# A change to a kernel

A Trainium2 kernel in raw Bass. Each change is traced through the code before it is run; then its result is given, and at the end why.

## The inputs

From the reference program:

~~~python
kernel_name = 'mk_gnn_resnorm_d2_gnn_r8_6564ee'
_drawn_inputs = setup_inputs
def setup_inputs(seed: int=0):
    np.random.seed(seed)
    _w = jnp.asarray
    def _rec_inputs():
        import jax
        import jax.numpy as jnp
        _gk = jax.random.key(seed)
        x = -0.000202 + 1 * jax.random.normal(jax.random.fold_in(_gk, 1), (12500, 256), jnp.float32)
        src = jax.random.randint(jax.random.fold_in(_gk, 2), (200000,), 0, 12500, jnp.int32)
        dst = jax.random.randint(jax.random.fold_in(_gk, 3), (200000,), 0, 12500, jnp.int32)
        _o = jnp.argsort(dst, stable=True)
        src = src[_o]
        dst = dst[_o]
        return (x, src, dst)
    x, src, dst = _rec_inputs()
    def _L0_gnn_setup():
        import jax, jax.numpy as jnp
        import numpy as np
        N_NODES = 3125
        N_EDGES = 50000
        D = 256
        key = jax.random.key(seed)
        k1, k2, k3, k4, k5 = jax.random.split(key, 5)
        feat = jax.random.normal(k1, (N_NODES, D), dtype=jnp.float32)
        src = jax.random.randint(k2, (N_EDGES,), 0, N_NODES, dtype=jnp.int32)
        dst = jax.random.randint(k3, (N_EDGES,), 0, N_NODES, dtype=jnp.int32)
        a = float(np.sqrt(6.0 / (D + D)))
        W1 = jax.random.uniform(k4, (D, D), minval=-a, maxval=a, dtype=jnp.float32)
        W2 = jax.random.uniform(k5, (D, D), minval=-a, maxval=a, dtype=jnp.float32)
        b = jnp.zeros((D,), dtype=jnp.float32)
        return {'feat': feat, 'W1': W1, 'W2': W2, 'b': b, 'src': src, 'dst': dst}
    _L0_gnn_all = _L0_gnn_setup()
    _L0_gnn_in = {k: v for k, v in _L0_gnn_all.items() if k in ('W1', 'W2', 'b')}
    del _L0_gnn_all
    def _L1_gnn_setup():
        import jax, jax.numpy as jnp
        import numpy as np
        N_NODES = 12500
        N_EDGES = 200000
        IN_DIM = 256
        OUT_DIM = 256
        key = jax.random.key(seed)
        k1, k2, k3 = jax.random.split(key, 3)
        x = jax.random.normal(k1, (N_NODES, IN_DIM), dtype=jnp.float32)
        limit = 0.1 * np.sqrt(6.0 / (IN_DIM + OUT_DIM))
        W = jax.random.uniform(k2, (OUT_DIM, IN_DIM), dtype=jnp.float32, minval=-limit, maxval=limit)
        b = jnp.zeros((OUT_DIM,), dtype=jnp.float32)
        edge_index = jax.random.randint(k3, (2, N_EDGES), 0, N_NODES, dtype=jnp.int64)
        return {'x': x, 'W': W, 'b': b, 'edge_index': edge_index}
    _L1_gnn_all = _L1_gnn_setup()
    _L1_gnn_in = {k: v for k, v in _L1_gnn_all.items() if k in ('W', 'b')}
    del _L1_gnn_all
    return {'x': x, 'src': src, 'dst': dst, 'L0_gnn_W1': _L0_gnn_in['W1'], 'L0_gnn_W2': _L0_gnn_in['W2'], 'L0_gnn_b': _L0_gnn_in['b'], 'L1_gnn_W': _L1_gnn_in['W'], 'L1_gnn_b': _L1_gnn_in['b']}
def setup_inputs(seed=0):
    import zlib
    import numpy as np
    out = dict(_drawn_inputs(seed))
    spreads = {'L0_gnn_b': (0.0, 0.8), 'L1_gnn_b': (0.0, 0.1)}
    factors = {'L0_gnn_W2': 3.893}
    for name, (base, spread) in spreads.items():
        noise = np.random.default_rng([zlib.crc32(name.encode()), seed]).standard_normal(out[name].shape)
        drawn = base * np.exp(spread * noise) if base else spread * noise
        out[name] = jnp.asarray(drawn.astype(out[name].dtype))
    for name, factor in factors.items():
        out[name] = (out[name] * factor).astype(out[name].dtype)
    return out
~~~

## The kernel

This version passes the check below. Parts that the changes do not touch are left out, as marked.

~~~python
import concourse.bass as bass
from concourse import mybir
from contextlib import ExitStack
F32, BF16, I32 = mybir.dt.float32, mybir.dt.bfloat16, mybir.dt.int32
ALU = mybir.AluOpType
ACT = mybir.ActivationFunctionType
AX = mybir.AxisListType
P = 128
D = 256
KF = D // P
NODES = 12500
EDGES = 200000
NW = -(-NODES // P)
NPAD = NW * P
LAST_ROWS = NODES - (NW - 1) * P
ROUNDS = NW // 2
U = 32
TILES = ROUNDS * U
GT = 8
GR = U // GT
GROUPS = TILES // GT
DW = D + 1
PITCH = 264
ACC_W = NW + 1
BLOCKS = -(-TILES // P)
FULL_TILES = EDGES // P
LAST_EDGES = EDGES - FULL_TILES * P
LAST_BLOCK_TILES = TILES - (BLOCKS - 1) * P
PAD_SRC = NPAD - 1
PAD_DST = NODES
HB = 16
PAIR = 2
# ... lines 33 to 35 left out
SRC_BATCHES = (TILES - STEP_TILES) // HB
SPANS = 8
HI = NW
GPB = P // GT
# ... lines 40 to 45 stand in the diff
QT = U // 4
FINAL = -(-EDGES // P) - (ROUNDS - 1) * U
X_CHUNKS = [(w, min(w + 14, NW)) for w in range(-8, NW, 14)]
X_CHUNKS[0] = (0, X_CHUNKS[0][1])
# ... lines 50 to 61 stand in the diff
        def sb(name, shape, dt=F32):
            return ctx.enter_context(nc.sbuf_tensor(name, shape, dt))
        def sem(name):
            return ctx.enter_context(nc.semaphore(name))
        big = sb("big", [P, ACC_W * DW])
        acc = big[:, :].rearrange("p (w f) -> p w f", w=ACC_W)
        x_all = big[:, 0:NW * D].rearrange("p (w f) -> p w f", w=NW)
        ring = sb("ring", [P, U, PITCH])
        ring_flat = ring[:, :, :].rearrange("p u f -> p (u f)")
        nat = [ring_flat[:, n * BLOCKS * P:(n + 1) * BLOCKS * P] for n in range(2)]
        nat_i = [ring_flat[:, (2 + n) * BLOCKS * P:(3 + n) * BLOCKS * P].bitcast(I32) for n in range(2)]
        src_col = sb("src_col", [P, TILES + U], I32)
# ... lines 74 to 82 stand in the diff
            "p (h a n c) -> p h a n c", h=2, a=HB // PAIR, c=PAIR)
        dst_hot = hot_space
        digit_t = hot_space[:, :, :, :].rearrange("p b t n -> p (b t n)")[:, 0:TILES].bitcast(I32)
        lo_hot = [hot[:, n, :, 0:P, :] for n in range(2)]
        hi_hot = [hot[:, n, :, P:P + HI, :] for n in range(2)]
        steps = dst_rel[:, :].bitcast(BF16)[:, 0:3 * SB * (P + HI)].rearrange("p (n t j) -> p n t j", n=3, t=SB)
        halves = sb("halves", [P, 2, 2, D])
        step_digits = halves[:, :, :, :].rearrange("p s h f -> p (s h f)")[:, 0:2 * STEP_TILES].rearrange(
            "p (d t) -> p d t", d=2)
        idx = sb("idx", [P, U], I32)
        ident = sb("ident", [P, P])
# ... lines 94 to 98 left out
        lane = sb("lane", [P, 1])
# ... lines 100 to 103 left out
        floor_i = sb("floor_i", [BLOCKS, GPB], I32)
        floor_late = sb("floor_late", [BLOCKS, GPB // GR, GR - LAST_K - 1], I32)
        floor_f = sb("floor_f", [BLOCKS, GPB])
        gmin_i = sb("gmin_i", [BLOCKS, GPB], I32)
        bad = sb("bad", [BLOCKS, 4])
        flag = sb("flag", [1, 1], I32)
        base_row = sb("base_row", [1, BLOCKS * GPB], I32)
        block_row = sb("block_row", [1, BLOCKS * GPB], I32)
        base_row_f = sb("base_row_f", [1, BLOCKS * GPB])
# ... lines 113 to 118 stand in the diff
        w2_s = sb("w2_s", [P, KF, D])
        wt_s = sb("wt_s", [P, KF, D])
        b0_s = sb("b0_s", [P, D])
        b1_s = sb("b1_s", [P, D])
        x_t = [sb(f"x_t{n}", [P, D]) for n in range(2)]
# ... lines 124 to 133 stand in the diff
        mv = sb("mv", [P, 2, 2])
        banks = ctx.enter_context(nc.psum_tensor("banks", [P, 8, 512], F32))
        def group_sum(buf):
            return banks[:, buf, 0:DW]
        hist = banks[:, 4, 0:HI]
        step_sums = banks[:, 3, 0:HI]
        turned = [banks[:, 4 + s, :] for s in range(2)]
        project = [banks[:, 6, s * D:(s + 1) * D] for s in range(2)]
        lane_row = banks[:, 7, 0:P]
# ... lines 143 to 146 left out
        x_loaded = sem("x_loaded")
# ... lines 148 to 162 left out
        w_turned = sem("w_turned")
# ... lines 164 to 168 left out
        steps_used = sem("steps_used")
        step_diffs_made = sem("step_diffs_made")
        counts_whole = sem("counts_whole")
# ... lines 172 to 182 stand in the diff
        acc_zeroed_act = sem("acc_zeroed_act")
        acc_zeroed = sem("acc_zeroed")
        idx_ready = sem("idx_ready")
        rows_in = [sem(f"rows_in{u}") for u in range(U)]
# ... lines 187 to 226 left out
        def _(sp):
# ... lines 228 to 230 left out
            for n, edges in enumerate((src, dst)):
                whole = (BLOCKS - 1) * P
                v = nat_i[n].rearrange("p (b e) -> p b e", b=BLOCKS)
                sp.dma_start(v[:, 0:BLOCKS - 1, :],
                             edges[0:whole * P].rearrange("(b p e) -> p b e", p=P, e=P)).then_inc(edges_loaded[n], 16)
                sp.dma_start(v[0:FULL_TILES - whole, BLOCKS - 1, :],
# ... lines 237 to 242 stand in the diff
            sp.dma_start(x_all[0:LAST_ROWS, NW - 1, :], x[(NW - 1) * P:NODES, :]).then_inc(x_loaded, 16)
            sp.dma_start(w1_s[:, :, :], w1.rearrange("(k p) n -> p k n", p=P)).then_inc(weights_loaded, 16)
            sp.dma_start(w2_s[:, :, :], w2.rearrange("(k p) n -> p k n", p=P)).then_inc(weights_loaded, 16)
            sp.dma_start(wl_s[0].rearrange("p a b -> p (a b)"), wl[0:P, :]).then_inc(weights_loaded, 16)
# ... lines 247 to 262 stand in the diff
                    sp.dma_start(x_t[s][:, :], rows).then_inc(x_in[s], 16)
                elif isinstance(w, int) and w == NW - 1:
                    sp.dma_start(x_t[s][0:LAST_ROWS, :], x[w * P:NODES, :]).then_inc(x_in[s], 16)
                else:
                    sp.dma_start(x_t[s][:, :], x[bass.ds(w * P, P), :]).then_inc(x_in[s], 16)
            def store(layer, m, w, s):
                sp.wait_ge(out_ready[s], node_no(layer, m) + 1)
                if layer == 0:
                    sp.dma_start(table[1][bass.ds(w * P, P), :], out_t[s][:, :]).then_inc(stored[s], 16)
                elif isinstance(w, int) and w == NW - 1:
                    sp.dma_start(out[w * P:NODES, :], out_t[s][0:LAST_ROWS, :]).then_inc(stored[s], 16)
                else:
                    sp.dma_start(out[bass.ds(w * P, P), :], out_t[s][:, :]).then_inc(stored[s], 16)
# ... lines 276 to 281 left out
            def layer_end(layer):
                for s in range(2):
                    sp.wait_ge(stored[s], 16 * ((layer + 1) * ROUNDS + 1))
                if layer == 0:
                    sp.sem_inc(table1_whole, 1)
            def sum_rows(layer, s, w):
                sp.dma_start(sums_t[:, s, :], sums_dram[layer][bass.ds(w * P, P), :]).then_inc(sums_in, 16)
# ... lines 289 to 295 left out
            def gather_by_hand(layer, j, half):
# ... lines 297 to 299 left out
                for first in range(half * P // 2, (half + 1) * P // 2, HAND_REGS):
                    sp.load(hand_regs, hand_idx[0:1, first:first + HAND_REGS])
                    for k in range(HAND_REGS):
                        row = sp.snap(hand_regs[k], min_val=0, max_val=NODES - 1)
                        sp.dma_start(hand[first + k:first + k + 1, :],
                                     table[layer][bass.ds(row, 1), :]).then_inc(hand_rows_in, 16)
            def hand_to_ring(layer, j):
                sp.wait_ge(hand_rows_in, 16 * P * (hand_no(layer, j) + 1))
                sp.wait_ge(groups_done, group_no(layer, 2 * j + 1, GR - 1) + 1)
                sp.dma_start(ring[:, HAND_U, 0:D], hand[:, :]).then_inc(hand_in_ring, 16)
# ... lines 310 to 344 left out
            with sp.Else():
                sp.wait_ge(acc_zeroed, 1)
                for n in range(2):
                    sp.dma_start(sums_dram[n][0:NPAD, :].rearrange("(p w) f -> p (w f)", p=P),
                                 big[:, 0:NW * DW]).then_inc(sums_zeroed, 16)
                    sp.dma_start(sums_dram[n][NPAD:NPAD + P, :], zeros[:, :]).then_inc(sums_zeroed, 16)
                for layer in range(2):
                    sp.wait_ge(tile_over, (layer + 1) * TILES + 1)
# ... lines 353 to 367 left out
        def _(g):
# ... lines 369 to 372 left out
            nc.gpsimd.iota(floor_i[:, :], pattern=[[2 * P, GPB // GR], [0, GR]], base=-2 * P,
                           channel_multiplier=2 * P * (GPB // GR)).then_inc(consts_made, 1)
            nc.gpsimd.iota(floor_late[:, :, :], pattern=[[2 * P, GPB // GR], [0, GR - LAST_K - 1]], base=0,
                           channel_multiplier=2 * P * (GPB // GR)).then_inc(consts_made, 1)
            nc.gpsimd.iota(dump_row[:, :], pattern=[[0, 1]], base=DUMP, channel_multiplier=1,
                           allow_small_or_imprecise_dtypes=True).then_inc(consts_made, 1)
            nc.gpsimd.memset(ident[:, :], 0.0).then_inc(consts_made, 1)
# ... lines 380 to 387 left out
            nc.gpsimd.affine_select(out=ident[:, :], in_=ident[:, :], compare_op=ALU.not_equal, fill=1.0, base=0,
# ... lines 389 to 393 left out
                nc.gpsimd.affine_select(out=between[:, :], in_=between[:, :], compare_op=ALU.not_equal, fill=value,
                                        base=offset, pattern=[[-1, P]], channel_multiplier=1).then_inc(consts_made, 1)
            def gather_quarter(layer, i, q, end=U):
# ... lines 397 to 417 stand in the diff
            disordered = g.value_load(flag[0:1, 0:1], min_val=0, max_val=1)
            with g.If(disordered == 0):
                for layer in range(2):
# ... lines 421 to 425 left out
                    with g.Fori(0, HAND_PAIRS) as j:
                        for q in range(4):
                            gather_quarter(layer, 2 * j + 1, q)
                        for q in range(4):
                            gather_quarter(layer, 2 * j + 2, q, HAND_U)
                    for q in range(4):
                        gather_quarter(layer, ROUNDS - 2, q)
                    for q in range(4):
                        gather_quarter(layer, ROUNDS - 1, q, FINAL)
            with g.Else():
# ... lines 436 to 443 stand in the diff
                        g.wait_ge(table1_whole, 1)
                    with g.Fori(0, TILES) as t:
                        g.wait_ge(one_idx_ready, layer * TILES + t + 1)
                        g.sem_inc(gather_turn, 1)
                        g.indirect_dma_start(ring[:, 0, 0:D], None, table[layer],
                                             bass.IndirectOffsetOnAxis(ap=idx[:, 0:1], axis=0)).then_inc(row_in, 16)
                        g.wait_ge(comb_ready, layer * TILES + t + 1)
                        g.sem_inc(gather_turn, 1)
                        g.indirect_dma_start(sums_dram[layer],
                                             bass.IndirectOffsetOnAxis(ap=idx[:, 1:2], axis=0), ring[:, 1, 0:DW], None,
                                             compute_op=ALU.add).then_inc(row_added, 16)
                        g.wait_ge(row_added, 16 * (layer * TILES + t + 1))
                        g.sem_inc(tile_over, 1)
        @block.scalar
        def _(act):
            for n in range(2):
                act.wait_ge(edges_turned, 1 + n)
                cols = banks[:, 4 * n:4 * n + 4, :].rearrange("p a b -> p (a b)")[:, 0:TILES]
                nc.scalar.copy((src_col[:, 0:TILES], dst_col[:, :])[n], cols).then_inc(edges_in_cols, 1)
# ... lines 463 to 465 left out
            nc.scalar.copy(idx[:, :], src_col[:, 0:U]).then_inc(idx_ready, 4)
            def step_batch(n, third):
                act.wait_ge(steps_used, n + 1)
                act.sem_inc(act_turn, 1)
                for t in range(SB):
                    for digit, (first, size) in enumerate(((0, P), (P, HI))):
                        last = nc.scalar.activation(steps[:, third, t, first:first + size], columns[:, 0:size], ACT.Sign,
                                                    bias=step_digits[:, digit, bass.ds(n * SB + t, 1)], scale=-1.0)
                last.then_inc(steps_made, 1)
            act.wait_ge(step_digits_made, 1)
            with act.Fori(0, STEP_BATCHES // 3) as b:
                for third in range(3):
# ... lines 478 to 485 stand in the diff
                    last = nc.scalar.activation(x_all[:, w, :], x_all[:, w, :], ACT.Copy, scale=r[:, w:w + 1])
                last.then_inc(x_scaled_act, 1)
            act.wait_ge(w_turned, 1)
            nc.scalar.copy(wt_s[:, :, :], banks[:, 0, :].rearrange("p (k o) -> p k o", k=KF)).then_inc(w_copied, 1)
            for c, (first, end) in enumerate(X_CHUNKS):
                if c % 2 == 1:
                    act.wait_ge(table_stored[c], 16)
                    whole = big[:, first * D:end * D].rearrange("p (w f) -> p w f", f=D)
                    last = nc.scalar.copy(whole, zeros[:, 0:D].unsqueeze(1).to_broadcast([P, end - first, D]))
            last.then_inc(acc_zeroed_act, 1)
            def refill(layer, i, q):
                act.wait_ge(groups_done, group_no(layer, i, q) + 1)
                act.sem_inc(act_turn, 1)
                nc.scalar.copy(idx[:, q * QT:(q + 1) * QT],
                               src_col[:, bass.ds(i * U + U + q * QT, QT)]).then_inc(idx_ready, 1)
            def clear_sums(m):
                act.wait_ge(mixed, 2 * m + 2)
                act.sem_inc(act_turn, 1)
                nc.scalar.copy(acc[:, bass.ds(2 * m, 2), :],
                               zeros[:, :].unsqueeze(1).to_broadcast([P, 2, DW])).then_inc(acc_zeroed, 1)
            def take_sums(m, sums):
                act.sem_inc(act_turn, 1)
                nc.scalar.copy(halves[:, :, 0, :], sums[:, :, 0:D]).then_inc(sums_taken, 1)
            def take_turned(layer, m):
                parts = 2 if layer == 0 else 1
                for s in range(2):
# ... lines 512 to 515 left out
                    nc.scalar.copy(a_t[s][:, 0:parts, :, :].rearrange("p h k n -> p (h k n)"),
                                   turned[s][:, 0:parts * D]).then_inc(a_ready[s], 1)
# ... lines 518 to 523 left out
            def round_(layer, i, finish):
                for q in range(4):
                    if finish and q == LAST_K + 1:
                        if layer == 0:
                            clear_sums(i - 1)
                        else:
                            act.wait_ge(groups_added, group_no(layer, i, LAST_K + 1) + SUMS)
                            take_sums(i - 1, acc[:, bass.ds(2 * i - 2, 2), :])
                        take_turned(layer, i - 1)
# ... lines 533 to 545 stand in the diff
                        act.wait_ge(groups_added, 2 * GROUPS + SUMS)
                        take_sums(ROUNDS - 1, acc[:, NW - 2:NW, :])
                    take_turned(layer, ROUNDS - 1)
                    roots(layer, ROUNDS - 1)
            with act.Else():
                for layer in range(2):
                    with act.Fori(0, TILES) as t:
                        act.wait_ge(tile_over, layer * TILES + t + 1)
                        act.sem_inc(act_turn, 1)
                        nc.scalar.copy(idx[:, 0:1], src_col[:, bass.ds(t, 1)]).then_inc(one_idx_ready, 1)
                    with act.Fori(0, ROUNDS) as m:
# ... lines 557 to 562 left out
        def _(v):
            def ordered():
                v.drain()
            def hot_batch(n, batch, half):
                v.wait_ge(hot_used, n + 1)
                for digit, hots, size in ((src_lo, lo_hot, P), (src_hi, hi_hot, HI)):
                    vals = digit[:, bass.ds(batch * HB, HB)].rearrange("p (a c) -> p a c", c=PAIR)
                    shape = [P, HB // PAIR, size, PAIR]
                    last = nc.vector.tensor_tensor(hots[half], vals.unsqueeze(2).to_broadcast(shape),
                                                   count_to[:, 0:size, :].unsqueeze(1).to_broadcast(shape), ALU.is_equal)
                last.then_inc(hot_made, 1)
# ... lines 574 to 577 left out
            nc.vector.memset(x_all[:, NW - 1, :], 0.0).then_inc(x_padded, 1)
# ... lines 579 to 583 left out
            nc.vector.tensor_reduce(bounds[:, 0, :], by_tile, AX.X, ALU.min)
            nc.vector.tensor_reduce(bounds[:, 1, :], by_tile, AX.X, ALU.max).then_inc(bounds_made, 1)
            v.wait_ge(edges_in_cols, 1)
            nc.vector.tensor_scalar(digit_t, src_col[:, 0:TILES], P - 1, None, ALU.bitwise_and)
            ordered()
            nc.vector.tensor_copy(src_lo[:, :], digit_t)
# ... lines 590 to 596 stand in the diff
                                               ALU.subtract)
            last.then_inc(step_digits_made, 1)
            v.wait_ge(consts_made, 17)
            hot_batch(0, 0, 0)
            hot_batch(1, 1, 1)
            with v.Fori(1, SRC_BATCHES // 2) as b:
# ... lines 603 to 605 left out
            for n, to in enumerate((gmin, gmax)):
                from_tiles = banks[0:BLOCKS, n, 0:P].rearrange("b (j t) -> b j t", t=GT)
                last = nc.vector.tensor_reduce(to[:, :], from_tiles, AX.X, (ALU.min, ALU.max)[n])
            last.then_inc(bounds_read, 1)
# ... lines 610 to 615 left out
            nc.vector.tensor_tensor(step_rows[1][:, 0:1], step_sums[:, 0:1], step_rows[0][:, HI - 1:HI],
                                    ALU.add).then_inc(step_diffs_made, 1)
# ... lines 618 to 620 left out
            nc.vector.reciprocal(r[:, :], root[:, :]).then_inc(r_made, 1)
            ordered()
            v.wait_ge(x_loaded, 32)
            for c, (first, end) in enumerate(X_CHUNKS):
                for w in range(first, end - (end - first) * 2 // 5):
                    nc.vector.tensor_scalar(x_all[:, w, :], x_all[:, w, :], r[:, w:w + 1], None, ALU.mult)
# ... lines 627 to 632 stand in the diff
                                  floor_late[:, :, :])
            ordered()
            nc.vector.tensor_tensor(gmax[:, :], gmax[:, :], gmin[:, :], ALU.subtract)
# ... lines 636 to 642 left out
            nc.vector.tensor_reduce(bad[:, 0:1], gmax[:, :], AX.X, ALU.max).then_inc(bad_counted, 1)
            v.wait_ge(bad_summed, 1)
            nc.vector.tensor_scalar(flag[:, :], banks[0:1, 2, 0:1], 0.0, None, ALU.is_gt).then_inc(flag_made, 1)
# ... lines 646 to 652 left out
            nc.vector.tensor_copy(digit_t, dst_col[:, :])
            ordered()
            nc.vector.tensor_scalar(digit_t, digit_t, P - 1, None, ALU.bitwise_and)
            ordered()
            nc.vector.tensor_copy(dst_rel[:, 0:TILES], digit_t)
            ordered()
            nc.vector.tensor_copy(dst_rel[:, TILES:TILES + AHEAD * GT], dst_rel[:, 0:AHEAD * GT])
            nc.vector.memset(ring[:, :, D:DW], 1.0).then_inc(ring_ones, 1)
            v.wait_ge(bases_spread, 1)
            for n, keep in enumerate((ALU.is_le, ALU.is_gt)):
# ... lines 663 to 679 stand in the diff
                    v.wait_ge(table_stored[c], 16)
                    nc.vector.memset(big[:, first * D:end * D], 0.0)
            for g in range(AHEAD):
                group_hot(g * GT, g, raw=True)
            def load_block(i, k):
                return v.value_load(block_row[0:1, bass.ds(i * GR + k, 1)], min_val=0, max_val=NW - 1)
            def add_group(layer, i, k, block):
                v.wait_ge(groups_done, group_no(layer, i, k) + 1)
                for n in range(2):
                    here = big[:, bass.ds((block + n) * DW, DW)]
                    last = nc.vector.scalar_tensor_tensor(here, group_sum(k), here_mask[:, n, bass.ds(i * GR + k, 1)],
                                                          here, ALU.mult, ALU.add)
                last.then_inc(groups_added, 1)
            def mix(m, sums):
                two = bass.ds(2 * m, 2)
                nc.vector.scalar_tensor_tensor(pair[0], sums[:, :, D], 0.0, r[:, two], ALU.is_gt, ALU.mult)
                for s in range(2):
# ... lines 697 to 699 left out
                    nc.vector.tensor_tensor(halves[:, s, 1, :], x_t[s][:, :], sums[:, s, 0:D],
                                            ALU.mult).then_inc(mixed, 1)
                ordered()
            def finish_sums(layer, m, sums):
# ... lines 704 to 720 left out
                else:
# ... lines 722 to 732 left out
                    v.wait_ge(projected, NW + 2 * m + 4)
# ... lines 734 to 755 left out
            def norm(layer, m):
# ... lines 757 to 759 left out
                for s in range(2):
                    nc.vector.tensor_scalar(out_t[s][:, :], out_t[s][:, :], mv[:, s, 0:1], scal[:, 6 + s:7 + s],
                                            ALU.subtract, ALU.mult).then_inc(out_ready[s], 1)
                ordered()
            def round_(layer, i, finish):
                block = load_block(i, 0)
# ... lines 766 to 773 stand in the diff
                    if finish and k >= LAST_K:
                        done = acc[:, bass.ds(2 * i - 2, 2), :]
                        if k == LAST_K and layer == 0:
                            mix(i - 1, done)
                        if k == LAST_K + 1:
                            finish_sums(layer, i - 1, done)
                            moments(layer, i - 1)
                        if k == LAST_K + 2:
                            norm(layer, i - 1)
# ... lines 783 to 786 left out
            with v.If(disordered == 0):
                v.wait_ge(acc_zeroed_act, 1)
                ordered()
                for layer in range(2):
                    if layer == 1:
                        v.wait_ge(acc_zeroed, ROUNDS)
# ... lines 793 to 800 left out
            with v.Else():
# ... lines 802 to 804 left out
                for layer in range(2):
                    with v.Fori(0, TILES) as t:
                        n = layer * TILES + t
                        v.wait_ge(tile_over, n + 1)
                        nc.vector.tensor_copy(scal[:, 5:6], dst_col[:, bass.ds(t, 1)]).then_inc(dcol_ready, 1)
                        ordered()
                        v.wait_ge(drow_spread, n + 1)
                        nc.vector.tensor_scalar(same(ring), banks[:, 0, 0:P], scal[:, 5:6], None,
                                                ALU.is_equal).then_inc(same_ready, 1)
# ... lines 814 to 836 left out
        def _(pe):
# ... lines 838 to 841 left out
            def turn_edges(n):
                pe.wait_ge(edges_float, n + 1)
                for b in range(BLOCKS):
                    rows = P if b < BLOCKS - 1 else LAST_BLOCK_TILES
                    last = nc.tensor.transpose(banks[:, 4 * n + b // 4, (b % 4) * P:(b % 4) * P + rows],
                                               nat[n][0:rows, b * P:(b + 1) * P], ident[0:rows, 0:rows])
                last.then_inc(edges_turned, 1)
            def hist_batch(n, half, first, last_one):
                pe.wait_ge(hot_made, n + 1)
                for t in range(HB):
                    last = nc.tensor.matmul(hist, lo_hot[half][:, t // PAIR, :, t % PAIR],
                                            hi_hot[half][:, t // PAIR, :, t % PAIR],
                                            start=first and t == 0, stop=last_one and t == HB - 1)
                last.then_inc(hot_used, 1)
            def step_batch(n, third, first, last_one):
                pe.wait_ge(steps_made, n + 1)
                for t in range(SB):
                    last = nc.tensor.matmul(step_sums, steps[:, third, t, 0:P], steps[:, third, t, P:P + HI],
                                            start=first and t == 0, stop=last_one and t == SB - 1)
                last.then_inc(steps_used, 1)
# ... lines 862 to 865 left out
            for n in range(2):
                last = nc.tensor.transpose(banks[0:BLOCKS, n, 0:P], bounds[:, n, :], ident[:, :])
            last.then_inc(bounds_turned, 1)
# ... lines 869 to 877 left out
            with pe.Fori(1, SPANS - 1) as n:
                span(n, False, False)
            span(SPANS - 1, False, True)
# ... lines 881 to 900 stand in the diff
                        pe.wait_ge(mixed, 2 * m + s + 1)
                    elif s == 0:
                        pe.wait_ge(sums_taken, m + 1)
                    for h in range(2 if layer == 0 else 1):
                        for k in range(KF):
                            place = (h * KF + k) * P
                            last = nc.tensor.transpose(turned[s][:, place:place + P], halves[:, s, h, k * P:(k + 1) * P],
                                                       ident[:, :])
                    last.then_inc(halves_turned, 1)
            def products(layer, m):
                weights = (w1_s, w2_s) if layer == 0 else (wt_s,)
                for s in range(2):
                    pe.wait_ge(a_ready[s], node_no(layer, m) + 1)
                    parts = [(a_t[s][:, h, k, :], w[:, k, :]) for h, w in enumerate(weights) for k in range(KF)]
                    for n, (left, right) in enumerate(parts):
                        last = nc.tensor.matmul(project[s], left, right, start=n == 0, stop=n == len(parts) - 1)
                    last.then_inc(projected, 1)
            def pace():
                pe.value_load(block_row[0:1, 0:1], min_val=0, max_val=NW - 1)
            def round_(layer, i, finish, end=U, by_hand=None, gathered=0):
                for k in range(GR):
                    pe.wait_ge(dst_hot_made, group_no(layer, i, k) + 1)
                    pe.wait_ge(groups_added, group_no(layer, i, k) + 1)
                    tiles = range(k * GT, min((k + 1) * GT, end))
                    for u in tiles:
                        if u == HAND_U and by_hand is not None:
# ... lines 927 to 932 stand in the diff
                        last = nc.tensor.matmul(group_sum(k), dst_hot[:, k % HOTS, u - k * GT, :], ring[:, u, 0:DW],
                                                start=u == tiles[0], stop=u == tiles[-1])
# ... lines 935 to 940 stand in the diff
                            products(layer, i - 1)
            pe.wait_ge(r_made, 1)
            pe.wait_ge(w_copied, 1)
# ... lines 944 to 946 left out
            with pe.If(disordered == 0):
                for layer in range(2):
                    round_(layer, 0, False)
                    with pe.Fori(0, HAND_PAIRS) as j:
# ... lines 951 to 988 left out
~~~

## The check

Each version is built for the chip and then run in the instruction-level simulator with its race detector on. The run must end, and the outputs must be finite and agree with the reference within bounds. A version can fail by a data race, a semaphore race, a deadlock, NaN or inf, wrong values, a read of memory that it has not written, or a refusal by the build. The simulator fills memory that was never written with NaN and refuses most reads of bytes that still belong to an earlier tile. The race detector takes semaphore waits and drains, with what follows from them, as order. Queue order serves between TensorE's matmuls and transposes, except in the row-tile case below; on another engine it does not order a compute instruction's write after an earlier compute instruction's read, whatever the distance. It also counts as data races, when nothing orders them, two engines on one PSUM bank and 32-partition quadrant, reads included; two matmuls from different row tiles of one tiling mode into one bank and quadrant; and two Pool instructions in which different Q7 cores both read or both write the same 16 partitions, the cores being counted from each operand's start partition. A wait on an engine's compute instruction covers its earlier compute instructions. Most reads of SBUF or PSUM bytes last written under another tensor's name are refused, padding included.

## Change 1, to the kernel above

~~~diff
--- before.py
+++ after.py
@@ -40,6 +40,8 @@
 LAST_K = 1
 TURN_U = 20
 MIX_U = 24
+SPREAD_U = 2
+LOOK_U = 14
 AHEAD = 3
 HOTS = 4
 SUMS = 4
@@ -50,12 +52,20 @@
 RAW = U
 DUMP = NPAD
 HAND_U = U - 1
+SPILL_U = HAND_U - 2
+SPILL_TILES = 2
+SPILL_ROUNDS = ROUNDS - 2
+SPILLS = [(i, SPILL_U + n) for i in range(1, 1 + SPILL_ROUNDS) for n in range(SPILL_TILES)]
+STAGE = 8
+RAW_FIRST = U - STAGE
+SPILLS_FIRST = 48
+SPILLS_A_CHUNK = 2
 HAND_REGS = 16
 HAND_PAIRS = (ROUNDS - 2) // 2
 def gnn(nc, x, src, dst, w1, w2, b0, wl, b1, out):
     table = [nc.dram_tensor("scaled_x", (NPAD, D), F32, kind="Internal").ap(),
              nc.dram_tensor("x1", (NPAD, D), F32, kind="Internal").ap()]
-    r_dram = nc.dram_tensor("r_table", (NPAD, 1), F32, kind="Internal").ap()
+    spill = nc.dram_tensor("early_rows", (len(SPILLS) * P, D), F32, kind="Internal").ap()
     base_dram = nc.dram_tensor("group_bases", (BLOCKS * GPB,), I32, kind="Internal").ap()
     sums_dram = [nc.dram_tensor(f"sums{n}", (NPAD + P, DW), F32, kind="Internal").ap() for n in range(2)]
     with ExitStack() as ctx:
@@ -74,9 +84,9 @@
         dst_col = sb("dst_col", [P, TILES])
         dst_rel = sb("dst_rel", [P, TILES + AHEAD * GT])
         src_lo = sb("src_lo", [P, TILES], BF16)
-        src_hi = sb("src_hi", [P, TILES], BF16)
+        src_hi = sb("src_hi", [P, TILES + 2 * U], BF16)
         hand = src_lo[:, 0:2 * D].bitcast(F32)
-        hand_idx = src_hi[0:1, 0:2 * P].bitcast(I32)
+        hand_idx = src_lo[0:1, 2 * D:2 * D + 2 * P].bitcast(I32)
         count_to = sb("count_to", [P, P, PAIR], BF16)
         hot_space = sb("hot_space", [P, HOTS, GT, P])
         hot = hot_space[:, :, :, :].rearrange("p b t n -> p (b t n)").bitcast(BF16)[:, 0:2 * HB * (P + HI)].rearrange(
@@ -113,6 +123,7 @@
         here_mask = sb("here_mask", [P, 2, GROUPS])
         r = sb("r", [P, NW])
         r_edge = sb("r_edge", [P, RAW])
+        r_spill = sb("r_spill", [P, SPILL_TILES])
         root = sb("root", [P, NW])
         columns = sb("columns", [P, P])
         w1_s = sb("w1_s", [P, KF, D])
@@ -124,10 +135,21 @@
         a_t = [sb(f"a_t{n}", [P, 2, KF, P]) for n in range(2)]
         out_t = [sb(f"out_t{n}", [P, D]) for n in range(2)]
         sums_t = sb("sums_t", [P, 2, DW])
+        kept = sums_t[:, :, :].rearrange("p s f -> p (s f)").bitcast(BF16)
+        spill_lo = kept[0:SPILL_ROUNDS, 0:2 * P]
+        lo_turned = kept[:, 2 * P:4 * P]
+        ident_b = kept[:, 4 * P:5 * P]
+        r_parts = kept[:, 5 * P:5 * P + 3 * HI].rearrange("p (n h) -> p n h", n=3)
+        spill_idx = out_t[0][0:SPILL_ROUNDS, :].bitcast(I32)
+        raw_idx = out_t[1][0:U, 0:P].bitcast(I32)
+        raw_lo = out_t[1][0:U, P:P + P // 2].bitcast(BF16)
+        found = a_t[0][:, :, :, :].rearrange("p h k n -> p (h k n)")[:, 0:4 * HI].rearrange("p (t h) -> p t h", t=4)
+        r_rest = a_t[0][:, :, :, :].rearrange("p h k n -> p (h k n)")[:, 0:HI]
+        raw_lo_turned = [a_t[1][:, n, :, :].rearrange("p k n -> p (k n)").bitcast(BF16) for n in range(2)]
         wl_s = [a_t[n][:, 0, :, :] for n in range(2)]
         e = [sb(f"e{n}", [P, D]) for n in range(2)]
+        spill_found = e[0][:, 0:2 * HI].rearrange("p (t h) -> p t h", t=2)
         step_rows = [e[n][:, 0:HI] for n in range(2)]
-        r_rows = e[0][0:NW, 0:P]
         scal = sb("scal", [P, 8])
         pair = [scal[:, 2 * n:2 * n + 2] for n in range(4)]
         stats = sb("stats", [P, 2, 6])
@@ -172,11 +194,16 @@
         degree_ready = sem("degree_ready")
         degree_rooted = sem("degree_rooted")
         r_made = sem("r_made")
-        r_turned = sem("r_turned")
-        r_rows_made = sem("r_rows_made")
-        r_stored = sem("r_stored")
+        early_idx_loaded = sem("early_idx_loaded")
+        spill_in = [sem(f"spill_in{n}") for n in range(STAGE)]
+        spilled = [sem(f"spilled{n}") for n in range(STAGE)]
+        spill_back = sem("spill_back")
+        lookup_made = sem("lookup_made")
+        lo_spread = sem("lo_spread")
+        lo_taken = sem("lo_taken")
+        r_spread = sem("r_spread")
+        r_taken = sem("r_taken")
         ring_ones = sem("ring_ones")
-        r_edges_in = [sem(f"r_edges_in{g}") for g in range(GR)]
         x_scaled_act = sem("x_scaled_act")
         x_scaled = sem("x_scaled")
         table_stored = [sem(f"table_stored{c}") for c in range(len(X_CHUNKS))]
@@ -237,6 +264,9 @@
                              edges[whole * P:FULL_TILES * P].rearrange("(p e) -> p e", e=P)).then_inc(edges_loaded[n], 16)
                 sp.dma_start(v[FULL_TILES - whole:FULL_TILES - whole + 1, BLOCKS - 1, 0:LAST_EDGES],
                              edges[FULL_TILES * P:EDGES].rearrange("(p e) -> p e", p=1)).then_inc(edges_loaded[n], 16)
+            sp.dma_start(spill_idx, src[U * P:(1 + SPILL_ROUNDS) * U * P].rearrange("(i u e) -> i u e", u=U, e=P)
+                         [:, SPILL_U:SPILL_U + SPILL_TILES, :]).then_inc(early_idx_loaded, 16)
+            sp.dma_start(raw_idx, src[0:U * P].rearrange("(u e) -> u e", e=P)).then_inc(early_idx_loaded, 16)
             sp.wait_ge(x_padded, 1)
             x_rows = x[0:(NW - 1) * P, :].rearrange("(w p) f -> p w f", p=P)
             sp.dma_start(x_all[:, 0:NW - 1, :], x_rows).then_inc(x_loaded, 16)
@@ -247,16 +277,24 @@
             sp.dma_start(wl_s[1].rearrange("p a b -> p (a b)"), wl[P:D, :]).then_inc(weights_loaded, 16)
             sp.dma_start(b0_s[:, :], b0.rearrange("(a n) -> a n", a=1).to_broadcast([P, D])).then_inc(weights_loaded, 16)
             sp.dma_start(b1_s[:, :], b1.rearrange("(a n) -> a n", a=1).to_broadcast([P, D])).then_inc(weights_loaded, 16)
+            def store_spill(n):
+                sp.wait_ge(spill_in[n % STAGE], 16 * (n // STAGE + 1))
+                sp.dma_start(spill[n * P:(n + 1) * P, :],
+                             ring[:, RAW_FIRST + n % STAGE, 0:D]).then_inc(spilled[n % STAGE], 16)
+            for n in range(SPILLS_FIRST):
+                store_spill(n)
             sp.wait_ge(bases_made, 1)
             sp.dma_start(base_dram.rearrange("(b j) -> b j", b=BLOCKS), gmin_i[:, :]).then_inc(bases_stored, 16)
             sp.wait_ge(bases_stored, 16)
             sp.dma_start(base_row[:, :], base_dram.rearrange("(a n) -> a n", a=1)).then_inc(bases_loaded, 16)
-            sp.wait_ge(r_rows_made, 1)
-            sp.dma_start(r_dram.rearrange("(w p) a -> w (p a)", p=P), r_rows).then_inc(r_stored, 16)
             for c, (first, end) in enumerate(X_CHUNKS):
                 sp.wait_ge(x_scaled, c + 1)
                 sp.dma_start(table[0][first * P:end * P, :].rearrange("(w p) f -> p w f", p=P),
                              x_all[:, first:end, :]).then_inc(table_stored[c], 16)
+                for n in range(SPILLS_FIRST + c * SPILLS_A_CHUNK, SPILLS_FIRST + (c + 1) * SPILLS_A_CHUNK):
+                    store_spill(n)
+            for n in range(SPILLS_FIRST + len(X_CHUNKS) * SPILLS_A_CHUNK, len(SPILLS)):
+                store_spill(n)
             def load_x(layer, m, w, s):
                 if layer == 1:
                     rows = table[1][bass.ds(w * P, P), :]
@@ -397,21 +435,31 @@
                 g.wait_ge(idx_ready, (layer * ROUNDS + i) * 4 + q + 1)
                 g.sem_inc(gather_turn, 1)
                 for u in range(q * QT, min((q + 1) * QT, end)):
+                    if layer == 0 and SPILL_U <= u < SPILL_U + SPILL_TILES:
+                        continue
                     g.indirect_dma_start(ring[:, u, 0:D], None, table[layer],
                                          bass.IndirectOffsetOnAxis(ap=idx[:, u:u + 1], axis=0)).then_inc(rows_in[u], 16)
             def gather_raw(u):
                 g.indirect_dma_start(ring[:, u, 0:D], None, x,
                                      bass.IndirectOffsetOnAxis(ap=idx[:, u:u + 1], axis=0)).then_inc(rows_in[u], 16)
-            def gather_r(u):
-                g.indirect_dma_start(r_edge[:, u:u + 1], None, r_dram,
-                                     bass.IndirectOffsetOnAxis(ap=idx[:, u:u + 1], axis=0)).then_inc(r_edges_in[u // GT], 16)
+            def gather_spill(n):
+                i, u = SPILLS[n]
+                if n >= STAGE:
+                    g.wait_ge(spilled[n % STAGE], 16 * (n // STAGE))
+                g.indirect_dma_start(ring[:, RAW_FIRST + n % STAGE, 0:D], None, x,
+                                     bass.IndirectOffsetOnAxis(ap=src_col[:, i * U + u:i * U + u + 1], axis=0)
+                                     ).then_inc(spill_in[n % STAGE], 16)
+            def spills_of(stage):
+                return len(range(stage, len(SPILLS), STAGE))
             g.wait_ge(idx_ready, 4)
             g.wait_ge(step_digits_made, 1)
-            for u in range(RAW):
+            for u in range(RAW_FIRST):
                 gather_raw(u)
-            g.wait_ge(r_stored, 16)
-            for u in range(RAW):
-                gather_r(u)
+            for n in range(len(SPILLS)):
+                gather_spill(n)
+            for u in range(RAW_FIRST, RAW):
+                g.wait_ge(spilled[u - RAW_FIRST], 16 * spills_of(u - RAW_FIRST))
+                gather_raw(u)
             for c in range(len(X_CHUNKS)):
                 g.wait_ge(table_stored[c], 16)
             g.wait_ge(flag_made, 1)
@@ -436,8 +484,6 @@
                 g.wait_ge(sums_zeroed, 64)
                 for u in range(RAW):
                     g.wait_ge(rows_in[u], 16)
-                for k in range(GR):
-                    g.wait_ge(r_edges_in[k], 16 * GT)
                 g.sem_inc(tile_over, 1)
                 for layer in range(2):
                     if layer == 1:
@@ -478,8 +524,6 @@
                     step_batch(3 * b + third, third)
             act.wait_ge(degree_ready, 1)
             nc.scalar.activation(root[:, :], r[:, :], ACT.Sqrt).then_inc(degree_rooted, 1)
-            act.wait_ge(r_turned, 1)
-            nc.scalar.copy(r_rows, banks[0:NW, 2, 0:P]).then_inc(r_rows_made, 1)
             act.wait_ge(x_loaded, 32)
             for first, end in X_CHUNKS:
                 for w in range(end - (end - first) * 2 // 5, end):
@@ -533,13 +577,27 @@
                     refill(layer, i, q)
                     if finish and q == LAST_K + 1:
                         roots(layer, i - 1)
+            def load_spill(i):
+                nc.scalar.dma_start(ring[:, SPILL_U:SPILL_U + SPILL_TILES, 0:D],
+                                    spill[bass.ds(i * SPILL_TILES * P, SPILL_TILES * P), :].rearrange(
+                                        "(n p) f -> p n f", p=P)).then_inc(spill_back, 16)
             act.wait_ge(flag_made, 1)
             disordered = act.value_load(flag[0:1, 0:1], min_val=0, max_val=1)
             with act.If(disordered == 0):
+                for n in range(STAGE):
+                    act.wait_ge(spilled[n], 16 * len(range(n, len(SPILLS), STAGE)))
                 for layer in range(2):
                     round_(layer, 0, False)
-                    with act.Fori(1, ROUNDS) as i:
-                        round_(layer, i, True)
+                    if layer == 0:
+                        load_spill(0)
+                        with act.Fori(1, SPILL_ROUNDS) as i:
+                            round_(layer, i, True)
+                            load_spill(i)
+                        for i in range(SPILL_ROUNDS, ROUNDS):
+                            round_(layer, i, True)
+                    else:
+                        with act.Fori(1, ROUNDS) as i:
+                            round_(layer, i, True)
                     if layer == 0:
                         clear_sums(ROUNDS - 1)
                     else:
@@ -590,7 +648,7 @@
             ordered()
             nc.vector.tensor_scalar(digit_t, src_col[:, 0:TILES], P.bit_length() - 1, None, ALU.arith_shift_right)
             ordered()
-            nc.vector.tensor_copy(src_hi[:, :], digit_t)
+            nc.vector.tensor_copy(src_hi[:, 0:TILES], digit_t)
             ordered()
             for n, digit in enumerate((src_lo, src_hi)):
                 last = nc.vector.tensor_scalar(step_digits[:, n, :], digit[:, TILES - STEP_TILES:TILES], 0.5, None,
@@ -627,6 +685,24 @@
                 ordered()
                 v.wait_ge(x_scaled_act, c + 1)
                 v.sem_inc(x_scaled, 1)
+            v.wait_ge(w_turned, 1)
+            v.wait_ge(early_idx_loaded, 32)
+            nc.vector.tensor_scalar(spill_idx, spill_idx, P - 1, None, ALU.bitwise_and)
+            nc.vector.tensor_scalar(raw_idx, raw_idx, P - 1, None, ALU.bitwise_and)
+            nc.vector.tensor_copy(ident_b, ident[:, :])
+            nc.vector.tensor_copy(r_parts[:, 0, :], r[:, :])
+            nc.vector.memset(src_hi[:, TILES:TILES + 2 * U], 0.0)
+            ordered()
+            nc.vector.tensor_copy(spill_lo, spill_idx)
+            nc.vector.tensor_copy(raw_lo, raw_idx)
+            nc.vector.tensor_tensor(r_rest, r[:, :], r_parts[:, 0, :], ALU.subtract)
+            ordered()
+            nc.vector.tensor_copy(r_parts[:, 1, :], r_rest)
+            ordered()
+            nc.vector.tensor_tensor(r_rest, r_rest, r_parts[:, 1, :], ALU.subtract)
+            ordered()
+            nc.vector.tensor_copy(r_parts[:, 2, :], r_rest).then_inc(lookup_made, 1)
+            ordered()
             nc.vector.tensor_copy(floor_f[:, :], floor_i[:, :])
             ordered()
             nc.vector.tensor_copy(floor_f[:, :].rearrange("b (i k) -> b i k", k=GR)[:, :, LAST_K + 1:],
@@ -663,17 +739,41 @@
                 nc.vector.tensor_scalar(here_mask[:, n, :], banks[:, 7, P:P + GROUPS], lane[:, 0:1], None, keep)
             nc.vector.tensor_copy(lane_row, count_to[:, :, 0])
             ordered()
-            def group_hot(first_tile, buf, raw=False):
+            def turn_lo(n, turned_lo, cols):
+                v.wait_ge(lo_spread, n + 1)
+                nc.vector.tensor_scalar(turned_lo, turned[0][:, 0:cols], lane[:, 0:1], None,
+                                        ALU.is_equal).then_inc(lo_taken, 1)
+            def find_r(n, space, first_tile, count, to):
+                shape = [P, count, HI]
+                nc.vector.tensor_tensor(space, src_hi[:, bass.ds(first_tile, count)].unsqueeze(2).to_broadcast(shape),
+                                        count_to[:, 0:HI, 0].unsqueeze(1).to_broadcast(shape), ALU.is_equal)
+                ordered()
+                v.wait_ge(r_spread, n + 1)
+                nc.vector.tensor_tensor(space, space, turned[1][:, 0:count * HI].rearrange("p (t h) -> p t h", t=count),
+                                        ALU.mult)
+                ordered()
+                nc.vector.tensor_reduce(to, space, AX.X, ALU.add).then_inc(r_taken, 1)
+            def group_hot(first_tile, buf, raw=False, early=False):
                 rel = dst_rel[:, bass.ds(first_tile, GT)].unsqueeze(2).to_broadcast([P, GT, P])
                 last = nc.vector.tensor_tensor(dst_hot[:, buf, :, :],
                                                lane_row.unsqueeze(1).to_broadcast([P, GT, P]),
                                                rel, ALU.is_equal)
                 if raw:
-                    v.wait_ge(r_edges_in[buf], 16 * GT)
                     ordered()
                     scale = r_edge[:, first_tile:first_tile + GT].unsqueeze(2).to_broadcast([P, GT, P])
                     last = nc.vector.tensor_tensor(dst_hot[:, buf, :, :], dst_hot[:, buf, :, :], scale, ALU.mult)
+                if early:
+                    ordered()
+                    for n in range(SPILL_TILES):
+                        row = dst_hot[:, buf, SPILL_U % GT + n, :]
+                        last = nc.vector.tensor_scalar(row, row, r_spill[:, n:n + 1], None, ALU.mult)
                 last.then_inc(dst_hot_made, 1)
+            for n in range(RAW // 4 + 1):
+                if n < RAW // 4:
+                    turn_lo(n, raw_lo_turned[n % 2], 4 * P)
+                if n > 0:
+                    find_r(n - 1, found, 4 * (n - 1), 4, r_edge[:, 4 * (n - 1):4 * n])
+                    ordered()
             nc.vector.memset(big[:, NW * D:ACC_W * DW], 0.0)
             for c, (first, end) in enumerate(X_CHUNKS):
                 if c % 2 == 0:
@@ -766,8 +866,13 @@
                 for k in range(GR):
                     first_tile = i * U + (k + AHEAD) * GT
                     group_hot(first_tile, (k + AHEAD) % HOTS,
-                              raw=layer == 0 and isinstance(i, int) and first_tile < RAW)
+                              raw=layer == 0 and isinstance(i, int) and first_tile < RAW,
+                              early=layer == 0 and finish and k == 0)
                     add_group(layer, i, k, block)
+                    if layer == 0 and k == 0:
+                        turn_lo(RAW // 4 + i, lo_turned, SPILL_TILES * P)
+                    if layer == 0 and k == LAST_K:
+                        find_r(RAW // 4 + i, spill_found, (i + 1) * U + SPILL_U, SPILL_TILES, r_spill[:, :])
                     if k < GR - 1:
                         block = load_block(i, k + 1)
                     ordered()
@@ -881,20 +986,38 @@
             pe.wait_ge(step_diffs_made, 1)
             nc.tensor.matmul(hist, between[:, :], step_rows[1], start=False, stop=True).then_inc(counts_whole, 1)
             pe.wait_ge(bounds_read, 1)
-            pe.wait_ge(r_made, 1)
-            nc.tensor.transpose(banks[0:NW, 2, 0:P], r[:, :], ident[:, :]).then_inc(r_turned, 1)
             pe.wait_ge(weights_loaded, 96)
             for o, half in enumerate(wl_s):
                 for k in range(KF):
                     last = nc.tensor.transpose(banks[:, 0, k * D + o * P:k * D + (o + 1) * P], half[:, k, :], ident[:, :])
             last.then_inc(w_turned, 1)
-            pe.wait_ge(r_rows_made, 1)
             pe.wait_ge(bad_counted, 1)
             nc.tensor.matmul(banks[0:1, 2, 0:1], bad[:, 0:1], ones[0:BLOCKS, 0:1],
                              start=True, stop=True).then_inc(bad_summed, 1)
             pe.wait_ge(bases_float, 1)
             nc.tensor.matmul(banks[:, 7, P:P + GROUPS], ones[0:1, :], base_row_f[:, 0:GROUPS],
                              start=True, stop=True).then_inc(bases_spread, 1)
+            def spread_lo(pick, rows, cols, place):
+                return nc.tensor.matmul(turned[0][:, place:place + cols], pick, rows, start=True, stop=True)
+            def look_up(n, turned_lo, count):
+                pe.wait_ge(lo_taken, n + 1)
+                for t in range(count):
+                    for part in range(3):
+                        last = nc.tensor.matmul(turned[1][:, t * HI:(t + 1) * HI], turned_lo[:, t * P:(t + 1) * P],
+                                                r_parts[:, part, :], start=part == 0, stop=part == 2)
+                last.then_inc(r_spread, 1)
+            pe.wait_ge(lookup_made, 1)
+            for n in range(RAW // 4 + 1):
+                if n < RAW // 4:
+                    if n > 0:
+                        pe.wait_ge(lo_taken, n)
+                    for t in range(4):
+                        last = spread_lo(ident_b[0:U, 4 * n + t:4 * n + t + 1].to_broadcast([U, P]), raw_lo, P, t * P)
+                    last.then_inc(lo_spread, 1)
+                if n > 0:
+                    if n > 1:
+                        pe.wait_ge(r_taken, n - 1)
+                    look_up(n - 1, raw_lo_turned[(n - 1) % 2], 4)
             def turn_halves(layer, m):
                 for s in range(2):
                     if layer == 0:
@@ -927,6 +1050,10 @@
                             pe.wait_ge(hand_in_ring, 16 * (layer * HAND_PAIRS + by_hand + 1))
                         elif u == HAND_U:
                             pe.wait_ge(rows_in[u], 16 * (layer * (ROUNDS - 1 - HAND_PAIRS) + gathered + 1))
+                        elif SPILL_U <= u < SPILL_U + SPILL_TILES and layer == 0 and finish:
+                            pe.wait_ge(spill_back, 16 * i)
+                        elif SPILL_U <= u < SPILL_U + SPILL_TILES:
+                            pe.wait_ge(rows_in[u], 16 * (layer + i + 1))
                         else:
                             rounds_before = layer * (ROUNDS if u < FINAL else ROUNDS - 1) + i
                             pe.wait_ge(rows_in[u], 16 * (rounds_before + 1))
@@ -935,6 +1062,11 @@
                         if u == tiles[-1]:
                             last.then_inc(groups_done, 1)
                         pace()
+                        if layer == 0 and u == SPREAD_U - 1:
+                            spread_lo(ident_b[0:SPILL_ROUNDS, bass.ds(i, 1)].to_broadcast([SPILL_ROUNDS, P]), spill_lo,
+                                      SPILL_TILES * P, 0).then_inc(lo_spread, 1)
+                        if layer == 0 and u == LOOK_U - 1:
+                            look_up(RAW // 4 + i, lo_turned, SPILL_TILES)
                         if finish and u == TURN_U - 1:
                             turn_halves(layer, i - 1)
                         if finish and u == MIX_U - 1:
~~~

### Trace

1. Hunks in diff order.
   - Constants: NW=98, ROUNDS=49, TILES=1568, FINAL=27. SPILL_U=29, SPILL_ROUNDS=47, 94 spills, STAGE=8, RAW_FIRST=24. `r_dram` is replaced by `spill` (94*128 rows).
   - `src_hi` grows by 64 columns and `hand_idx` moves to `src_lo`. `r_spill` is new. There are new views of `sums_t`, `out_t`, `a_t` and `e[0]`, and new semaphores.
   - SP: two index loads, and 94 `store_spill` split 48, 8*2, 30.
   - Pool: the layer 0 gathers of u=29,30 are skipped, `gather_spill` is new, `gather_r` is gone.
   - ACT: the `r_rows` copy is gone, `load_spill` is a DMA on the ACT queue.
   - DVE: digit preparation, `turn_lo`, `find_r`, `early` scaling.
   - PE: the transpose of `r` is gone; `spread_lo` and `look_up` use banks 4 and 5.

2. Views. `sums_t` has 514 fp32, so 1028 bf16. `r_parts` ends at 640+3*98=934, which fits. `spill_idx` is [47,256] and `raw_idx` [32,128]. `raw_lo` is 64 fp32 columns, 128 bf16. `found` needs 392 of 512 columns and each `raw_lo_turned` holds 512 bf16. `src_hi` is read up to round 48: (49*32+29)+2=1599, below 1632, and columns 1568..1631 are zeroed by the memset. `hand` takes `src_lo` 0:512 and `hand_idx` 512:768, disjoint. Only 136 bytes per partition are added, and the total cannot be formed from the printed lines.

3. Is the load into `spill_idx` well formed? The destination is [47,256]; the source after the slice is [47,2,128]. Element counts agree (12032), and the order i,u,e matches row-major in 256 columns. The other printed DMAs give both sides one shape, as with `wl_s[0].rearrange("p a b -> p (a b)")`. The printed code does not say whether the builder insists on that, and the Trainium skill does not say. The data placement is right; this stays a residual build risk.

4. Staging handshake. For n=0..7 the gathers into slots 24..31 run freely. Gather 8 waits `spilled[0]` >= 16, which store 0 gives. Store n waits `spill_in[n%8]` at 16*(n//8+1). Gather 93 (stage 5) waits 16*11, met by store 85. The final raw gathers wait 16*12 for stages 0..5 and 16*11 for 6,7, matching 94. Each semaphore has one DMA in flight, so no count is met by a different DMA. Slots 24 and 25 overlap `nat_i[1]`, whose end is 6656; the Pool's `step_digits_made` wait precedes every gather, and the printed reads through DVE come earlier.

5. Can SP and Pool block each other? SP issues all weight loads before the first store. After 48 stores it waits `bases_made`. DVE reaches that behind `bounds_turned`, before its own wait for `w_turned`, whose PE transposes need `weights_loaded` 96 (six loads) and `bounds_read`. DVE's scaling loop waits for ACT and `x_loaded`, not for `table_stored`. Pool then needs stores 48 onward, which SP does between the chunks and after the last one, after `x_scaled`. No cycle appears in the printed waits.

6. Index tiles. `SPILLS` starts at round 1, and the load into `spill_idx` starts at src[U*P], so row i is round i+1. `load_spill(i)` reads block i*256, spills 2i and 2i+1, also round i+1. Round 48 stops at u=26, so it needs none. Source tiles go to 1534, below the padding at 1562.

7. Reload of ring slots 29,30. `load_spill(i)` follows round i's last `refill`, which waits `groups_done` for group 3, so PE has finished reading. PE in round i waits `spill_back` 16*i: round 1 needs 16 from load 0, round 24 needs 384, round 47 needs 752 from load 46. `Fori(1, 47)` gives loads 1..46, 47 in total. The next load waits for a PE group after that wait, so only one is in flight. ACT waited all `spilled` totals before reading `spill`. Layer 1 waits rows_in at 16*(1+i+1); layer 0 gave one increment, so round 0 of layer 1 meets 32.

8. Prelude lookup. `spread_lo` gives out[m,j]=raw_lo[4n+t,j] on every partition: K=32, bf16 on both sides. `turn_lo` makes the one-hot over `lane`, whose fill is left out. `look_up` yields [edge, 98] values of r; three bf16 parts restore fp32. The start flag of t=1 clears the bank's bits after t=0's group has closed; the Trainium skill's PSUM page says bits, not data, are cleared, so t=0's result stays.

9. Order in the prelude. For n=0, spread 0, then `turn_lo(0)`. For n=1, PE waits `lo_taken` 1, spreads, looks up 0. For n=2, spread 2 waits `lo_taken` 2; look_up(1) waits `r_taken` 1. At n=8 only look_up(7) remains, waiting `r_taken` 7. `turn_lo(2)` rewrites buffer 0 after `lo_spread` 3, issued behind look_up(0). DVE reads one bank while PE writes the other. `wl_s` is overwritten only after `w_turned`. Dependent DVE steps have drains between them.

10. Round 0 in layer 0. Spread at u=1 writes bank 4, already read by `turn_lo(7)`. DVE's k=0 does add_group(0), then `turn_lo(8)`. PE's look_up at u=13 waits `lo_taken` 9. That wait also follows find_r(7), so bank 5 is free. At k=1 DVE waits for group 1, which ends at u=15, after look_up. No cycle.

11. Middle round, i=24, against the projections. `turn_halves` writes banks 4 and 5 at u=19, after waiting `mixed`. In DVE `find_r` stands before `mix` in the k=1 pass, so the wait covers its bank 5 read; `lo_taken` covers bank 4. ACT's reads of both banks signal `a_ready`, which `products` waits for at u=23. The spread in round 25 therefore follows them. For layer 0, `e[0]` uses stemming from `projected` also lie behind `mixed`; the lines of its previous users are left out.

12. Scaling. Round i, k=0 makes hot buffer 3 for tiles 24..31. Rows 5 and 6 are tiles 29 and 30, multiplied by `r_spill` from round i-1's k=1. The rewrite of `r_spill` at k=1 follows the drain closing k=0. Column D becomes r-scaled, but `mix` only tests it with `is_gt`; the raw groups already work that way. Round 48's lookup uses column 48 of 47 identity rows: zeros, finite, unused.

13. Removed blocks. The sources and waits of `r_turned`, `r_rows_made`, `r_stored` and `r_edges_in` go together. `r_edge` is now written by DVE before `group_hot(raw=True)`, with drains. The semaphores grow by 16.

14. Operands. The stationary operand uses a zero column step; the Trainium skill's TensorE page puts column steps from -1023 to 1024 in the weight-load range, so zero is not singled out. `find_r` has at most one PSUM input. The plain DMA on ACT is HWDGE.

15. Weighing. No data or count fault was found. The riskiest new access is PE's rewrite of bank 5 against `find_r`'s read, closed by `pe.wait_ge(mixed, 2 * m + s + 1)`. What remains is the unequal DMA shapes and the unseen lines. The forecast is a pass.

Verdict before the run: it passes the check (chance of passing: 73 in 100).

### Result

The version failed with a data race.

~~~text
RaceCondition: Single-core race (core 0)
WRITE(r) without proper synchronization with prior op READ(r) which is Activation instruction #582, but this WRITE is only synchronized with Activation instructions through #581.
Prior Instruction I-8027 : ACT Activation wait:S[x_loaded]>=32 out=[dt.float32@big_set+1024:[[25443, 128], [1, 256]]] in=[dt.float32@big_set+1024:[[25443, 128], [1, 256]], 0, dt.float32@r_set+4:[[98, 128], [1, 1]], 0] func=ActivationFunctionType.Copy 
Current Instruction I-8546 : DVE Reciprocal wait:S[degree_rooted]>=1 out=[dt.float32@r_set:[[98, 128], [1, 98]]] in=[dt.float32@root_set:[[98, 128], [1, 98]]]  update:S[r_made]++1
~~~

## Why change 1 failed

Another version passed the same check. Against the failing version:

~~~diff
--- before.py
+++ after.py
@@ -524,6 +524,7 @@
                     step_batch(3 * b + third, third)
             act.wait_ge(degree_ready, 1)
             nc.scalar.activation(root[:, :], r[:, :], ACT.Sqrt).then_inc(degree_rooted, 1)
+            act.wait_ge(r_made, 1)
             act.wait_ge(x_loaded, 32)
             for first, end in X_CHUNKS:
                 for w in range(end - (end - first) * 2 // 5, end):
~~~

The change deletes two lines from ACT: `act.wait_ge(r_turned, 1)` and the copy into `r_rows`. PE incremented `r_turned` after `pe.wait_ge(r_made, 1)`, so that wait also held ACT until DVE's `nc.vector.reciprocal(r[:, :], root[:, :]).then_inc(r_made, 1)` had finished.

Without it, ACT goes from the Sqrt, which increments `degree_rooted`, to `act.wait_ge(x_loaded, 32)` and the scaling copies with `scale=r[:, w:w + 1]`. The load of `x` does not depend on the reciprocal. DVE waits only for `degree_rooted`, which fits the message's "through #581"; #581 is likely the Sqrt.

The first chunk is (0, 6), so ACT starts at `w` = 6 - 2 = 4. In elements that is `big_set+1024` and `r_set+4`, exactly instruction #582 (I-8027). Its read and the write of I-8546 are unordered.

The added `act.wait_ge(r_made, 1)` orders ACT's scaling reads of `r` after the write, so it cures the fault. The rule is in the message, and the architecture page of the Trainium skill says engines run in parallel and synchronize only through semaphores. A chip could be harmed: if `x` is already loaded, ACT can scale by the values from which the root was taken instead of their reciprocal root. That outcome was not run.

The trace in hindsight. Step 13 went wrong: "The sources and waits of `r_turned`, `r_rows_made`, `r_stored` and `r_edges_in` go together." It matched names and did not ask what else each removed wait ordered. The diff prints `act.wait_ge(r_turned, 1)` two lines above `act.wait_ge(x_loaded, 32)`, with only the removed copy between them, and the removed PE lines show `pe.wait_ge(r_made, 1)` before the transpose. After the edit, no printed ACT wait between the Sqrt and `scale=r[:, w:w + 1]` covers the reciprocal.

Step 5 looked at the scaling loop only for deadlock and not for the source of `r`. Step 15's "No data or count fault was found" and its choice of bank 5 as the riskiest access fall with step 13.

Step 14 leaned on a column-step range that the Trainium skill gives as a condition for fast weight load, which does not settle whether a zero step is legal. The counts recheck: 94 spills, net 16 semaphores, 136 bytes.

To carry over. When a change removes a wait together with the operation it served, list what the same engine reads next and find which remaining wait still covers the writer of each operand, including order that reached it through a third engine.
